# A change to a kernel

A Trainium2 kernel in raw Bass. Each change is traced through the code before it is run; then its result is given, and at the end why.

## The inputs

From the reference program:

~~~python
kernel_name = 'mk_prb_d1_jaxref_r8_c0c512'
~~~

The reference program's inputs, by name, type and shape:

~~~text
L0_attn_hidden_states: float32 [2, 512, 512]
L0_attn_qkv_w: float32 [12288, 512]
L0_attn_out_w: float32 [512, 4096]
L0_attn_gate_w: float32 [4096, 512]
L0_attn_norm_w: float32 [4096]
L0_ffn_W_base: float32 [512, 512]
L0_ffn_b_base: float32 [512]
L0_ffn_W_router: float32 [8, 512]
L0_ffn_A: float32 [8, 16, 512]
L0_ffn_B: float32 [8, 512, 16]
~~~

## The kernel

This version passes the check below. Parts that the changes do not touch are left out, as marked.

~~~python
from contextlib import ExitStack
import concourse.bass as bass
from concourse import mybir
F32 = mybir.dt.float32
F32R = mybir.dt.float32r
ALU = mybir.AluOpType
ACT = mybir.ActivationFunctionType
AX = mybir.AxisListType
P = 128
BATCH, SEQ, HID = 2, 512, 512
HEADS, D = 32, 128
KC = HID // P
TB = SEQ // P
NTB = BATCH * TB
GH = 2
GROUPS = HEADS // GH
EXPERTS, RANK, TOP_K = 8, 16, 2
ER = EXPERTS * RANK
# ... lines 19 to 22 left out
STEPS = 8
UNITS = 8
V1, V2, QK1, QK2, G23, QK3, QK0, G01 = range(UNITS)
LAST = -UNITS
# ... lines 27 to 29 left out
UNIT_OF_HEAD = (LAST + QK0, QK1, QK2, QK3)
# ... lines 31 to 33 left out
ROW = {"p": 0, "r": 0, "q": 1, "x": 1}
COL = {"p": 0, "r": 1, "q": 0, "x": 1}
BANK_AT = {(0, 0): "p", (0, 1): "r", (1, 0): "q", (1, 1): "x"}
HALF = 2 * P
G_AT = (0, 1, 2, 0, 2, 1, 0, 2)
G_FREE = (-4, 0, 0, 4, 4, 8, 8, 12)
SLOPES = tuple(2.0 ** (-8.0 / HEADS * (h + 1)) * (1.0 - 1 / (32 - 1 + 1e-5) + 1e-5) for h in range(HEADS))
def at_least(eng, sem, value):
    if isinstance(value, int) and value <= 0:
        return
    eng.wait_ge(sem, value)
def unit(g, i):
    return UNITS * g + i
def ev(g, i):
    return 6 * g + EV[i]
# ... lines 49 to 56 left out
def build(nc, x, w_chunks, norm_w, a_router, b_base, slopes, out):
# ... lines 58 to 63 stand in the diff
        def sb(name, shape, dt=F32, at=ctx):
            return at.enter_context(nc.sbuf_tensor(name, shape, dt))
        def bank(name, n=1):
# ... lines 67 to 73 stand in the diff
            near = [sb(f"near{i}", [P, HEADS // 2, 2 * P], at=early) for i in range(2)]
# ... lines 75 to 84 left out
        sum_sq = sb("sum_sq", [P, BATCH, SEQ])
# ... lines 86 to 106 stand in the diff
                q_hi[b] = sb(f"q_hi{b}", [P, SEQ], F32R, within)
                q_lo[b] = sb(f"q_lo{b}", [P, SEQ], F32R, within)
                k_hi[b] = sb(f"k_hi{b}", [P, 2, P], F32R, within)
# ... lines 110 to 114 left out
        with ExitStack() as before:
# ... lines 116 to 122 left out
            sb("between", [P, 480], at=before)
            h_keep = sb("h_keep", [P, NTB, ER + EXPERTS], at=before)
            rank, hot1, hot2, sm = (sb(f"sm{i}", [P, NTB, EXPERTS], at=before) for i in range(4))
# ... lines 126 to 131 stand in the diff
                for b in range(BATCH):
                    v_hi[r, b] = sb(f"v_hi{r}{b}", [P, 2, 256], F32R, within)
                    v_lo[r, b] = sb(f"v_lo{r}{b}", [P, 2, 256], F32R, within)
                    v_01[r, b] = sb(f"v_01{r}{b}", [P, 2, 256], at=within)
                    v_3[r, b] = sb(f"v_3{r}{b}", [P, 256], at=within)
            p_hi = sb("p_hi", [P, 2, HALF], F32R, within)
            p_lo = sb("p_lo", [P, 2, HALF], F32R, within)
            p_odd = sb("p_odd", [P, 2, P], at=within)
            g_hi = [sb(f"g_hi{i}", [P, SEQ], F32R, within) for i in range(3)]
# ... lines 141 to 146 stand in the diff
            bt_hi = sb("bt_hi", [P, HID], F32R, after)
            bt_lo = sb("bt_lo", [P, HID], F32R, after)
            base_b = sb("base_b", [P, HID], at=after)
# ... lines 150 to 156 left out
        score = bank("score", 2)
        side = bank("side")[:, 0, :]
        att = bank("att")[:, 0, :]
# ... lines 160 to 175 left out
        first_silu, first_high, first_low, first_gate = sem("first_silu"), sem("first_high"), sem("first_low"), sem("first_gate")
        t1_made, t2_made, t3_made, t4_made = sem("t1_made"), sem("t2_made"), sem("t3_made"), sem("t4_made")
        t_hi_done, t_lo_done = sem("t_hi_done"), sem("t_lo_done")
        h_ready, h_kept, route, route_act, hw_done = sem("h_ready"), sem("h_kept"), sem("route"), sem("route_act"), sem("hw_done")
        hw_turned, hwt_done = sem("hw_turned"), sem("hwt_done")
        combos, wohi, wolo = sem("combos"), sem("wohi"), sem("wolo")
        whi = {j: sem(f"whi{j}") for j in range(1, 5)}
        wlo = {j: sem(f"wlo{j}") for j in range(1, 5)}
        m_done = {m: sem(f"m{m}_done") for m in range(1, 8)}
        m1_copied, u2_made, u2_copied, u3_copied = sem("m1_copied"), sem("u2_made"), sem("u2_copied"), sem("u3_copied")
        c22_made, c12_made = sem("c22_made"), sem("c12_made")
        silued = {c: sem(f"silued_{c}") for c in "pqrx"}
        high = {c: sem(f"high_{c}") for c in "pqrx"}
# ... lines 189 to 196 stand in the diff
        hwhi_done, hwlo_done, bthi_done, btlo_done = sem("hwhi_done"), sem("hwlo_done"), sem("bthi_done"), sem("btlo_done")
        rms_ready, result_done, scaled = sem("rms_ready"), sem("result_done"), sem("scaled")
        e_ready, e_added, part_done = sem("e_ready"), sem("e_added"), sem("part_done")
        root_done = [sem(f"root_done{b}") for b in range(BATCH)]
        last_out, last_done = sem("last_out"), sem("last_done")
# ... lines 202 to 212 left out
        def _(sp):
# ... lines 214 to 222 left out
            def load_near(head):
                at_least(sp, odd_masked, 2 * head)
                at_least(sp, masked, 2 * head)
                sp.dma_start(table[:], near_dram[bass.ds(head, 1)].rearrange("a p n -> (a p) n")).then_inc(near_in, 16)
# ... lines 227 to 232 stand in the diff
                sp.dma_start(acc[:, t, :], x_tok[:, t, :]).then_inc(x_in[t], 16)
            load_rows(0, 0, 3)
            for t in range(TB, NTB):
# ... lines 236 to 238 left out
            sp.dma_start(slope[:], slopes.rearrange("(a h) -> a h", a=1).to_broadcast([P, HEADS])).then_inc(slope_in, 16)
            sp.dma_start(norm[:], norm_w).then_inc(norm_in, 16)
# ... lines 241 to 243 left out
            for i in range(2):
# ... lines 245 to 247 left out
                sp.wait_ge(near_made, HEADS // 2 * (i + 1))
                sp.dma_start(near_dram[HEADS // 2 * i:HEADS // 2 * (i + 1)].rearrange("h p n -> p h n"), near[i][:]).then_inc(near_out, 16)
            sp.wait_ge(near_out, 32)
# ... lines 251 to 266 stand in the diff
                sp.wait_ge(wolo, 2 * g + 1)
# ... lines 268 to 270 left out
                    load_base(1, FFN_W[0], FFN_W[2])
# ... lines 272 to 277 stand in the diff
                    sp.wait_ge(hw_out, 16)
# ... lines 279 to 284 left out
                if final:
# ... lines 286 to 293 stand in the diff
                    unit_taken(g, G01)
# ... lines 295 to 301 left out
            sp.wait_ge(att_ready, STEPS * (SGS - 1) + 4)
            sp.dma_start(base_b[:], b_base.rearrange("(a h) -> a h", a=1).to_broadcast([P, HID])).then_inc(bias_in, 16)
            for b in range(BATCH):
                sp.wait_ge(cross_ready, STEPS * SGS - 1 + b)
# ... lines 306 to 532 left out
        def _(act):
# ... lines 534 to 536 left out
            def copy(out_, in_, **kw):
                return act.activation(out_, in_, ACT.Copy, **kw)
            def units(g):
# ... lines 540 to 559 left out
                def before(i, b):
                    return STEPS * g + 2 * (HEAD_OF[i] - 1) + b + 1
                def silu(i, c):
                    b = COL[c]
                    made(i, c)
                    if i == V1:
                        at_least(act, att_ready, STEPS * (g - 1) + 4 * ROW[c] + 2 + b + 1)
                        to, of = v_01[ROW[c], b][:, :, :].rearrange("p t n -> p (t n)"), banks[c]
# ... lines 568 to 573 stand in the diff
                        to = of = banks[c]
                    act.activation(to, of, ACT.Silu).then_inc(silued[c], 1)
                def whole(i, c):
# ... lines 577 to 581 left out
                    else:
                        act.wait_ge(silued[c], ev(g, i) + 1)
# ... lines 584 to 616 left out
            def body(g, first=False, final=False):
# ... lines 618 to 647 left out
                def out_weight(k):
# ... lines 649 to 652 left out
                    copy(wo_hi[:, :, :].rearrange("p a n -> p (a n)"), raw[0][:, :, :].rearrange("p a n -> p (a n)")).then_inc(wohi, 1)
                def probs(s):
                    N = STEPS * g + s
                    act.wait_ge(odd_masked, N + 1)
                    act.wait_ge(masked, N + 1)
                    at_least(act, att_ready, N)
# ... lines 659 to 669 stand in the diff
                    at_least(act, cross_ready, N)
                    copy(state_hi[:], side[:, HALF:HALF + D]).then_inc(shi_done, 1)
                def squares(s):
                    if first and s < 0:
                        return
                    N = STEPS * g + s
                    act.wait_ge(att_whole, N + 1)
                    at_least(act, summed, N)
                    act.activation(square[:], att, ACT.Square).then_inc(squared, 1)
                def gated_hi(s):
                    if first and s < 0:
                        return
                    N = STEPS * g + s
# ... lines 683 to 685 left out
                if final:
# ... lines 687 to 716 left out
                    hi(V2, "x")
# ... lines 718 to 723 stand in the diff
                    weight(QK1, 4)
                    gated_hi(0)
# ... lines 726 to 732 stand in the diff
                    whole(QK1, "p")
# ... lines 734 to 754 left out
                    weight(G23, 2)
# ... lines 756 to 761 stand in the diff
                    gated_hi(2)
                    silu(QK2, "x")
# ... lines 764 to 770 stand in the diff
                    weight(QK3, 3)
# ... lines 772 to 776 left out
                    whole(QK2, "r")
# ... lines 778 to 783 stand in the diff
                    gated_hi(3)
# ... lines 785 to 791 left out
                    copy_u2(QK3)
# ... lines 793 to 799 stand in the diff
                    weight(G01, 2)
# ... lines 801 to 818 left out
                    keys(6)
                    copy_u2(QK0)
                    gated_hi(5)
# ... lines 822 to 831 stand in the diff
                    copy_u2(G01)
# ... lines 833 to 869 left out
                hi(V2, "x")
# ... lines 871 to 876 stand in the diff
                weight(QK1, 4)
                gated_hi(0)
# ... lines 879 to 885 stand in the diff
                whole(QK1, "p")
# ... lines 887 to 907 left out
                weight(G23, 2)
# ... lines 909 to 914 stand in the diff
                gated_hi(2)
                silu(QK2, "x")
# ... lines 917 to 923 stand in the diff
# ... lines 924 to 930 left out
# ... lines 931 to 936 stand in the diff
# ... lines 937 to 943 left out
# ... lines 944 to 950 stand in the diff
# ... lines 951 to 975 left out
# ... lines 976 to 987 stand in the diff
# ... lines 988 to 1109 left out
        def _(dve):
# ... lines 1111 to 1131 left out
                def make_c22(i):
                    n = unit(g, i)
                    dve.wait_ge(m_done[5], n + 1)
                    dve.wait_ge(u3_copied, n + 1)
                    dve.tensor_tensor(xs[:], br, xs[:], ALU.add).then_inc(c22_made, 1)
# ... lines 1137 to 1141 left out
                def lo(i, c):
                    dve.wait_ge(high[c], ev(g, i) + 1)
                    r, b = ROW[c], COL[c]
                    if i == V1:
                        low, whole, high_ = v_lo[r, b][:, 0, :], v_01[r, b][:, 0, :], v_hi[r, b][:, 0, :]
                    elif i == V2:
                        low, whole, high_ = v_lo[r, b][:, 1, :], banks[c][:, 0:256], v_hi[r, b][:, 1, :]
                    elif r == 1:
                        low, whole, high_ = k_lo[b][:], even(k_all[b][:]), k_hi[b][:]
                    else:
                        low, whole, high_ = q_lo[b][:], banks[c], q_hi[b][:]
                    dve.tensor_tensor(low, whole, high_.bitcast(F32), ALU.subtract).then_inc(free[c], 1)
                return make_u2, make_c22, make_c12, lo
            def body(g, first=False, final=False):
# ... lines 1156 to 1159 left out
                def make_c22(i):
                    if not (first and i < 0):
                        make_c22_(i)
# ... lines 1163 to 1165 left out
                def lo(i, c):
                    if not (first and i < 0):
                        lo_(i, c)
                def take_fades():
                    if first:
# ... lines 1171 to 1176 stand in the diff
                    dve.wait_ge(near_in, 16 * (4 * g + s // 2) + 16)
                    at_least(dve, att_ready, N)
                    dve.tensor_tensor(p_odd[:], score[:, :, HALF:HALF + P], table[:, 0:P].unsqueeze(1).to_broadcast([P, 2, P]),
# ... lines 1180 to 1182 left out
                def probs_lo(s):
                    dve.wait_ge(phi_done, STEPS * g + s + 1)
                    dve.tensor_tensor(p_lo[:], score[:, :, 0:HALF], p_hi[:].bitcast(F32), ALU.subtract).then_inc(plo_done, 1)
# ... lines 1186 to 1190 left out
                def fade_cross(s):
                    N = STEPS * g + s
                    dve.wait_ge(cross_ready, N + 1)
                    dve.wait_ge(fade_in, 16 * (4 * g + s // 2) + 16)
                    dve.tensor_tensor(cross[:], side[:, 0:HALF], fade[:], ALU.mult).then_inc(cross_made, 1)
# ... lines 1196 to 1302 left out
                def last_result(t):
# ... lines 1304 to 1307 left out
                    for i, cols in enumerate((slice(0, 256), slice(256, HID)) if t == TB - 1 else (slice(0, HID),)):
# ... lines 1309 to 1314 stand in the diff
# ... lines 1315 to 1320 left out
# ... lines 1321 to 1335 stand in the diff
# ... lines 1336 to 1340 left out
# ... lines 1341 to 1350 stand in the diff
# ... lines 1351 to 1353 left out
# ... lines 1354 to 1382 stand in the diff
# ... lines 1383 to 1385 left out
# ... lines 1386 to 1393 stand in the diff
                    make_c12(QK3)
# ... lines 1395 to 1414 stand in the diff
# ... lines 1415 to 1418 left out
# ... lines 1419 to 1425 stand in the diff
                    mean_square(0, 0)
# ... lines 1427 to 1432 stand in the diff
# ... lines 1433 to 1449 left out
# ... lines 1450 to 1455 stand in the diff
# ... lines 1456 to 1461 left out
# ... lines 1462 to 1476 stand in the diff
# ... lines 1477 to 1481 left out
# ... lines 1482 to 1491 stand in the diff
# ... lines 1492 to 1494 left out
# ... lines 1495 to 1523 stand in the diff
# ... lines 1524 to 1526 left out
# ... lines 1527 to 1534 stand in the diff
                make_c12(QK3)
# ... lines 1536 to 1556 stand in the diff
# ... lines 1557 to 1560 left out
# ... lines 1561 to 1570 stand in the diff
                make_c22(G01)
# ... lines 1572 to 1580 left out
            part = (range(2), range(2, TB), range(TB, NTB))
# ... lines 1582 to 1654 left out
        def _(pe):
            def three(out_, a_hi, a_lo, b_hi, b_lo, start, stop):
                pe.matmul(out_, a_hi, b_hi, start=start, stop=False, skip_group_check=True)
                pe.matmul(out_, a_hi, b_lo, start=False, stop=False, skip_group_check=True)
                return pe.matmul(out_, a_lo, b_hi, start=False, stop=stop, skip_group_check=True)
# ... lines 1660 to 1662 left out
            def product(g, i, m, by_token=False, base=False):
# ... lines 1664 to 1679 left out
                if by_token:
                    for t in range(2):
                        tok = slice((2 * pair + t) * P, (2 * pair + t + 1) * P)
                        for kc in range(2):
                            mm = three(banks[b][:, t * 256:t * 256 + 256], hi[:, kc, tok], lo[:, kc, tok],
                                       w_hi[kc][:, wi, :], w_lo[kc][:, wi, :], fresh and t == 0 and kc == 0, kc == 1)
                else:
                    for kc in range(2):
                        w = slice(kc * P, kc * P + P)
                        mm = three(banks[b], w_hi[i % 2][:, wi, w], w_lo[i % 2][:, wi, w], hi[:, kc, :], lo[:, kc, :],
                                   fresh and kc == 0, kc == 1)
                mm.then_inc(m_done[m], 1)
            def body(g, first=False, final=False):
                def prod(i, *ms):
                    for m in ms:
                        if first and i == V1:
                            if m == 5:
                                pe.wait_ge(first_gate, 3)
# ... lines 1698 to 1704 stand in the diff
                        at_least(pe, free[c], n + 1)
                    if first and s == 0:
# ... lines 1707 to 1730 stand in the diff
                                       skip_group_check=True)
                    mm.then_inc(state_made, 1)
                def inter(s):
                    N, b = STEPS * g + s, s % 2
                    pe.wait_ge(slo_done, N + 1)
                    three(side[:, 0:HALF], state_hi[:], state_lo[:], q_hi[b][:, HALF:], q_lo[b][:, HALF:], True, True).then_inc(cross_ready, 1)
                def attend(s):
                    N = STEPS * g + s
                    b, r = s % 2, s // 4
                    pe.wait_ge(odd_masked, N + 1)
                    pe.wait_ge(plo_done, N + 1)
# ... lines 1742 to 1752 stand in the diff
                    at_least(pe, hwt_done, b)
                    for t in range(TB):
                        mm = pe.transpose(outp[:, t * P:t * P + P], h_keep[:, b * TB + t, 0:ER], ident[:])
                    mm.then_inc(hw_turned, 1)
                def output(*ts):
                    for t in ts:
# ... lines 1759 to 1767 left out
                        last = t - 12 if final else -1
# ... lines 1769 to 1778 left out
                        for cols in (slice(0, 256), slice(256, HID)) if last == TB - 1 else (slice(0, HID),):
# ... lines 1780 to 1782 left out
                            for h in range(2):
                                s = (2 * pair + h) * 2 + b
                                mm = three(to[:, cols], g_hi[G_AT[s]][:, tok], g_lo[G_AT[s]][:, tok], wo_hi[:, h, cols], wo_lo[:, h, cols],
                                           h == 0, h == 1)
                            mm.then_inc(out_ready if last < 0 else last_out, 1)
                def more_experts(u):
# ... lines 1789 to 1791 left out
                    for t in range(2):
                        mm = expert(score[:, u, t * 256:t * 256 + 256], TB + 2 * u + t, 1, t == 0)
                    mm.then_inc(e_ready, 1)
                def rms(b, n):
                    pe.wait_ge(summed, STEPS * SGS - 1 + b)
                    pe.wait_ge(cross_made, STEPS * SGS)
                    if n == 1:
                        pe.wait_ge(pow_ready, 4)
                    for t in range(TB):
                        mm = pe.matmul(side[:, TB * b + t:TB * b + t + 1], sum_sq[:, b, t * P:t * P + P], ones[:],
                                       start=True, stop=True, skip_group_check=True)
                    mm.then_inc(rms_ready, 1)
# ... lines 1804 to 1850 stand in the diff
# ... lines 1851 to 1853 left out
# ... lines 1854 to 1869 stand in the diff
                    output(6)
                    inter(5)
# ... lines 1872 to 1878 stand in the diff
                    prod(QK0, 5, 7)
                    inter(6)
# ... lines 1881 to 1887 stand in the diff
                    inter(7)
# ... lines 1889 to 1901 left out
# ... lines 1902 to 1953 stand in the diff
# ... lines 1954 to 1956 left out
# ... lines 1957 to 1972 stand in the diff
                output(6)
                inter(5)
# ... lines 1975 to 1981 stand in the diff
                prod(QK0, 5, 7)
                inter(6)
# ... lines 1984 to 1990 stand in the diff
                prod(G01, 1)
                inter(7)
# ... lines 1993 to 1999 left out
            def turn_tokens(t):
# ... lines 2001 to 2003 left out
                for c in range(KC):
                    mm = pe.transpose(turn[t % 4][:, c * P:(c + 1) * P], acc[:, t, c * P:(c + 1) * P], ident[:])
                mm.then_inc(turned, 1)
            def router(t):
                pe.wait_ge(xt_done, max(t, TB + t // 3) + 1)
                at = t % 3 * (ER + EXPERTS)
# ... lines 2010 to 2119 left out
~~~

## The check

Each version is built for the chip and then run in the instruction-level simulator with its race detector on. The run must end, and the outputs must be finite and agree with the reference within bounds. A version can fail by a data race, a semaphore race, a deadlock, NaN or inf, wrong values, a read of memory that it has not written, or a refusal by the build. The simulator fills memory that was never written with NaN and refuses most reads of bytes that still belong to an earlier tile.

## Change 1, to the kernel above

~~~diff
--- before.py
+++ after.py
@@ -58,6 +58,7 @@
     x_tok = x.rearrange("b (t p) c -> p (b t) c", p=P)
     out_tok = out.rearrange("b (t p) c -> p (b t) c", p=P)
     near_dram = nc.dram_tensor("near_dram", (HEADS, P, 2 * P), F32, kind="Internal").ap()
+    keys_dram = nc.dram_tensor("keys_dram", (2, P, D // 32, 64), F32, kind="Internal").ap()
     hw_dram = nc.dram_tensor("hw_dram", (P, NTB * P), F32, kind="Internal").ap()
     ctx = ExitStack()
     with ctx:
@@ -67,7 +68,8 @@
             return ctx.enter_context(nc.psum_tensor(name, [P, n, 512], F32))
         def sem(name):
             return ctx.enter_context(nc.semaphore(name))
-        sb("pad", [P, 96])
+        k_fade = sb("k_fade", [P, 2, HEADS])
+        rs = sb("rs", [P, 4, NTB])
         b_hi = sb("b_hi", [P, 3, 2, SEQ], F32R)
         b_lo = sb("b_lo", [P, 3, 2, SEQ], F32R)
         with ExitStack() as early:
@@ -86,21 +88,11 @@
         square = sb("square", [P, SEQ])
         table = sb("table", [P, HALF])
         fade = sb("fade", [P, HALF])
+        k_blocks = sb("k_blocks", [P, HALF])
         keys_t = sb("keys_t", [P, 2, D])
         state_hi = sb("state_hi", [P, D], F32R)
         state_lo = sb("state_lo", [P, D], F32R)
         cross = sb("cross", [P, HALF])
-        ident = sb("ident", [P, P])
-        ones = sb("ones", [P, 1])
-        slope = sb("slope", [P, HEADS])
-        places = sb("places", [P, 2])
-        k_fade = sb("k_fade", [P, 2, HEADS])
-        norm = sb("norm", [P, HEADS])
-        half_norm = sb("half_norm", [P, HEADS])
-        norm_now = sb("norm_now", [P, 4])
-        k_fade_now = sb("k_fade_now", [P, 2, 4])
-        minus_half = sb("minus_half", [P, NTB])
-        rs = sb("rs", [P, 4, NTB])
         q_hi, q_lo, k_hi, k_lo, q_odd, k_all, y = ([None] * BATCH for _ in range(7))
         for b in range(BATCH):
             with ExitStack() as within:
@@ -126,6 +118,8 @@
             top1, top2, pick, gap = (sb(f"sm1_{i}", [P, NTB], at=before) for i in range(4))
             stats = sb("stats", [P, NTB, 6], at=before)
             mean_var = sb("mean_var", [P, NTB, 2], at=before)
+            norm = sb("norm", [P, HEADS], at=before)
+            ident = sb("ident", [P, P], at=before)
         with ExitStack() as within:
             v_hi, v_lo, v_01, v_3 = ({} for _ in range(4))
             for r in range(2):
@@ -141,6 +135,13 @@
             g_lo = [sb(f"g_lo{i}", [P, SEQ], F32R, within) for i in range(3)]
             wo_hi = sb("wo_hi", [P, 2, HID], F32R, within)
             wo_lo = sb("wo_lo", [P, 2, HID], F32R, within)
+            ones = sb("ones", [P, 1], at=within)
+            slope = sb("slope", [P, HEADS], at=within)
+            places = sb("places", [P, 2], at=within)
+            half_norm = sb("half_norm", [P, HEADS], at=within)
+            norm_now = sb("norm_now", [P, 4], at=within)
+            k_fade_now = sb("k_fade_now", [P, 2, 4], at=within)
+            minus_half = sb("minus_half", [P, NTB], at=within)
         with ExitStack() as after:
             hw_hi = sb("hw_hi", [P, NTB * P], F32R, after)
             hw_lo = sb("hw_lo", [P, NTB * P], F32R, after)
@@ -189,8 +190,8 @@
         free = {c: sem(f"free_{c}") for c in "pqrx"}
         scored, odd_masked, masked, phi_done, plo_done = (
             sem(n) for n in ("scored", "odd_masked", "masked", "phi_done", "plo_done"))
-        k_turned, k_faded, fades_now, state_made, shi_done, slo_done = (
-            sem(n) for n in ("k_turned", "k_faded", "fades_now", "state_made", "shi_done", "slo_done"))
+        k_turned, keys_out, keys_in, k_faded, fades_now, state_made, shi_done, slo_done = (
+            sem(n) for n in ("k_turned", "keys_out", "keys_in", "k_faded", "fades_now", "state_made", "shi_done", "slo_done"))
         cross_ready, cross_made, att_whole = sem("cross_ready"), sem("cross_made"), sem("att_whole")
         att_ready, squared, summed, gated_done = sem("att_ready"), sem("squared"), sem("summed"), sem("gated_done")
         ghi_done, glo_done, out_ready, acc_done = sem("ghi_done"), sem("glo_done"), sem("out_ready"), sem("acc_done")
@@ -227,6 +228,15 @@
             def load_fade(head):
                 at_least(sp, cross_made, 2 * head)
                 sp.dma_start(fade[:], near_dram[bass.ds(head, 1), 0:1].rearrange("a p n -> (a p) n").to_broadcast([P, HALF])).then_inc(fade_in, 16)
+            def move_keys(g, s):
+                sp.wait_ge(k_turned, STEPS * g + s + 1)
+                for i in range(D // 32):
+                    sp.dma_start(keys_dram[s % 2, :, i, :].rearrange("(j t) n -> t j n", j=4),
+                                 k_blocks[32 * i:32 * i + 32, :].rearrange("t (j n) -> t j n", j=4)).then_inc(keys_out, 16)
+                sp.wait_ge(keys_out, 64 * (STEPS * g + s + 1))
+                at_least(sp, state_made, STEPS * g + s)
+                for a in range(2):
+                    sp.dma_start(keys_t[:, a, :].rearrange("p (i c) -> p i c", c=32), keys_dram[s % 2, :, :, 32 * a:32 * a + 32]).then_inc(keys_in, 16)
             def unit_taken(g, i):
                 sp.wait_ge(wlo[3], unit(g, i) + 1)
             for t in (0, 2):
@@ -251,16 +261,20 @@
             load_near(0)
             load_fade(0)
             def body(g, first=False, final=False):
+                move_keys(g, 0)
                 unit_taken(g, V1)
                 load_rows(0, 20 * g + 5, 20 * g + 6)
                 unit_taken(g, V2)
                 load_rows(1, 20 * g + 10, 20 * g + 12)
+                move_keys(g, 1)
                 load_near(4 * g + 1)
                 unit_taken(g, QK1)
                 load_rows(0, 20 * g + 8, 20 * g + 9)
                 load_fade(4 * g + 1)
                 unit_taken(g, QK2)
                 load_rows(1, 20 * g + 13, 20 * g + 17)
+                move_keys(g, 2)
+                move_keys(g, 3)
                 if first:
                     sp.wait_ge(hwt_done, 2)
                     sp.dma_start(hw_dram, hw_t).then_inc(hw_out, 16)
@@ -272,6 +286,7 @@
                 else:
                     load_rows(1, 20 * g + 20, 20 * g + 22)
                 load_near(4 * g + 2)
+                move_keys(g, 4)
                 load_fade(4 * g + 2)
                 unit_taken(g, QK3)
                 if final:
@@ -286,8 +301,11 @@
                     load_base(1, FFN_W[1], FFN_W[3])
                 else:
                     load_rows(1, 20 * g + 23, 20 * g + 27)
+                move_keys(g, 5)
                 load_near(4 * g + 3)
+                move_keys(g, 6)
                 load_fade(4 * g + 3)
+                move_keys(g, 7)
                 if not final:
                     sp.wait_ge(wolo, 2 * g + 2)
                     load_v(0, 0, 20 * g + 21, 20 * g + 31, 3)
@@ -568,6 +586,7 @@
                     elif i == V2:
                         to = of = banks[c][:, 0:256]
                     elif ROW[c] == 1:
+                        at_least(act, scored, before(i, b))
                         at_least(act, k_turned, before(i, b))
                         to, of = k_all[b][:], banks[c]
                     else:
@@ -659,11 +678,10 @@
                     copy(p_hi[:], score[:, :, 0:HALF]).then_inc(phi_done, 1)
                 def keys(s):
                     N, h = STEPS * g + s, s // 2
-                    act.wait_ge(k_turned, N + 1)
+                    act.wait_ge(keys_in, 32 * (N + 1))
                     act.wait_ge(fades_now, g + 1)
-                    at_least(act, state_made, N)
-                    copy(keys_t[:, 0, :], side[:, 0:P], scale=k_fade_now[:, 0, h:h + 1])
-                    copy(keys_t[:, 1, :], side[:, P:HALF], scale=k_fade_now[:, 1, h:h + 1]).then_inc(k_faded, 1)
+                    copy(keys_t[:, 0, :], keys_t[:, 0, :], scale=k_fade_now[:, 0, h:h + 1])
+                    copy(keys_t[:, 1, :], keys_t[:, 1, :], scale=k_fade_now[:, 1, h:h + 1]).then_inc(k_faded, 1)
                 def state_high(s):
                     N = STEPS * g + s
                     act.wait_ge(state_made, N + 1)
@@ -718,6 +736,7 @@
                     weight(QK1, 3)
                     silu(V2, "r")
                     whole(V2, "r")
+                    keys(1)
                     squares(0)
                     copy_m1(QK1)
                     hi(V2, "r")
@@ -726,7 +745,6 @@
                     copy_u2(QK1)
                     weight(QK2, 3)
                     probs(1)
-                    keys(1)
                     silu(QK1, "p")
                     copy_u3(QK1)
                     state_high(1)
@@ -756,6 +774,7 @@
                     copy_u3(QK2)
                     whole(QK2, "p")
                     weight(G23, 4)
+                    keys(3)
                     squares(2)
                     hi(QK2, "p")
                     silu(QK2, "q")
@@ -764,7 +783,6 @@
                     hi(QK2, "q")
                     hi(QK2, "x")
                     probs(3)
-                    keys(3)
                     weight(QK3, 1)
                     copy_m1(G23)
                     state_high(3)
@@ -778,6 +796,7 @@
                     weight(QK3, 4)
                     hi(QK2, "r")
                     squares(3)
+                    keys(4)
                     hw_high()
                     copy_u3(G23)
                     gate(G23, "x")
@@ -793,7 +812,6 @@
                     silu(QK3, "p")
                     whole(QK3, "p")
                     probs(4)
-                    keys(4)
                     copy_u3(QK3)
                     state_high(4)
                     weight(G01, 1)
@@ -822,10 +840,10 @@
                     out_weight(1)
                     state_high(6)
                     copy_u3(QK0)
+                    keys(7)
                     squares(6)
                     gated_hi(6)
                     probs(7)
-                    keys(7)
                     state_high(7)
                     copy_m1(G01)
                     squares(7)
@@ -871,6 +889,7 @@
                 weight(QK1, 3)
                 silu(V2, "r")
                 whole(V2, "r")
+                keys(1)
                 squares(0)
                 copy_m1(QK1)
                 hi(V2, "r")
@@ -879,7 +898,6 @@
                 copy_u2(QK1)
                 weight(QK2, 3)
                 probs(1)
-                keys(1)
                 silu(QK1, "p")
                 copy_u3(QK1)
                 state_high(1)
@@ -909,6 +927,7 @@
                 copy_u3(QK2)
                 whole(QK2, "p")
                 weight(G23, 4)
+                keys(3)
                 squares(2)
                 hi(QK2, "p")
                 silu(QK2, "q")
@@ -917,7 +936,6 @@
                 hi(QK2, "q")
                 hi(QK2, "x")
                 probs(3)
-                keys(3)
                 weight(QK3, 1)
                 copy_m1(G23)
                 state_high(3)
@@ -931,6 +949,7 @@
                 weight(QK3, 4)
                 hi(QK2, "r")
                 squares(3)
+                keys(4)
                 copy_u3(G23)
                 gate(G23, "x")
                 gated_hi(3)
@@ -944,7 +963,6 @@
                 silu(QK3, "p")
                 whole(QK3, "p")
                 probs(4)
-                keys(4)
                 copy_u3(QK3)
                 state_high(4)
                 weight(G01, 1)
@@ -976,12 +994,12 @@
                 whole(QK0, "p")
                 copy_u3(QK0)
                 hi(QK0, "p")
+                keys(7)
                 squares(6)
                 silu(QK0, "q")
                 gated_hi(6)
                 hi(QK0, "q")
                 probs(7)
-                keys(7)
                 silu(QK0, "x")
                 weight(NEXT + V1, 1)
                 hi(QK0, "x")
@@ -1171,6 +1189,16 @@
                         dve.wait_ge(near_made, HEADS + 2)
                     at_least(dve, k_faded, STEPS * g)
                     dve.tensor_copy(k_fade_now[:], k_fade[:, :, bass.ds(4 * g, 4)]).then_inc(fades_now, 1)
+                def turn_keys(s):
+                    N, b = STEPS * g + s, s % 2
+                    if first and s < 2:
+                        dve.wait_ge(first_silu, {0: 2, 1: 4}[b])
+                    else:
+                        u = UNIT_OF_HEAD[s // 2]
+                        dve.wait_ge(silued["qx"[b]], ev(g, u) + 1)
+                    at_least(dve, keys_out, 64 * N)
+                    dve.transpose(k_blocks[:, :].rearrange("p (j a c) -> p j a c", a=2, c=32),
+                                  k_all[b][:, 0:HALF].rearrange("p (a j c) -> p j a c", a=2, c=32)).then_inc(k_turned, 1)
                 def mask(s):
                     N = STEPS * g + s
                     dve.wait_ge(scored, N + 1)
@@ -1309,6 +1337,7 @@
                         dve.wait_ge(last_out, t + i + 1)
                         combined(TB + t, (bq if cols.start else last_bank[t])[:, cols], acc[:, TB + t, cols], cols).then_inc(last_done, 1)
                 if final:
+                    turn_keys(0)
                     take_fades()
                     make_c12(LAST + G01)
                     make_u2(V1)
@@ -1321,15 +1350,16 @@
                     add_out(-4)
                     lo(V1, "x")
                     lo(V1, "r")
+                    turn_keys(1)
                     make_u2(V2)
                     add_out(-3)
                     state_low(0)
                     lo(V2, "p")
-                    fade_cross(0)
                     make_c22(V2)
                     make_c12(V2)
                     lo(V2, "q")
                     lo(V2, "x")
+                    fade_cross(0)
                     add_cross(0)
                     gate_att(0)
                     make_u2(QK1)
@@ -1341,10 +1371,11 @@
                     state_low(1)
                     make_c22(QK1)
                     lo(QK1, "p")
-                    fade_cross(1)
                     lo(QK1, "q")
+                    turn_keys(2)
                     make_c12(QK1)
                     lo(QK1, "x")
+                    fade_cross(1)
                     add_cross(1)
                     gate_att(1)
                     mask(2)
@@ -1354,29 +1385,32 @@
                     add_out(-1)
                     gated_lo(1)
                     state_low(2)
+                    turn_keys(3)
+                    make_c22(QK2)
                     fade_cross(2)
-                    make_c22(QK2)
                     add_cross(2)
                     gate_att(2)
                     lo(QK2, "p")
                     mask(3)
                     gated_lo(2)
                     lo(QK2, "q")
+                    turn_keys(4)
                     lo(QK2, "x")
                     probs_lo(3)
                     make_c12(QK2)
                     state_low(3)
                     add_out(0)
                     make_u2(G23)
-                    fade_cross(3)
                     add_out(1)
                     lo(QK2, "r")
+                    fade_cross(3)
                     add_cross(3)
                     gate_att(3)
                     add_out(2)
                     make_c22(G23)
                     add_out(3)
                     gated_lo(3)
+                    turn_keys(5)
                     make_c12(G23)
                     add_out(4)
                     make_u2(QK3)
@@ -1386,8 +1420,8 @@
                     state_low(4)
                     make_c22(QK3)
                     mask(5)
+                    lo(QK3, "p")
                     fade_cross(4)
-                    lo(QK3, "p")
                     add_cross(4)
                     gate_att(4)
                     probs_lo(5)
@@ -1395,20 +1429,22 @@
                     gated_lo(4)
                     lo(QK3, "x")
                     lo(QK3, "q")
+                    turn_keys(6)
                     state_low(5)
                     add_out(6)
+                    lo(QK3, "r")
                     fade_cross(5)
-                    lo(QK3, "r")
                     add_cross(5)
                     gate_att(5)
                     mask(6)
                     make_u2(QK0)
                     probs_lo(6)
+                    turn_keys(7)
                     gated_lo(5)
                     add_out(7)
                     state_low(6)
+                    make_c22(QK0)
                     fade_cross(6)
-                    make_c22(QK0)
                     add_cross(6)
                     gate_att(6)
                     add_base(QK0, "p")
@@ -1419,7 +1455,6 @@
                     make_c12(QK0)
                     state_low(7)
                     add_out(8)
-                    fade_cross(7)
                     add_base(QK0, "r")
                     add_experts(0)
                     add_base(QK0, "x")
@@ -1427,6 +1462,7 @@
                     add_out(9)
                     make_u2(G01)
                     add_experts(1)
+                    fade_cross(7)
                     add_cross(7)
                     gate_att(7)
                     inverse_root(0, 0)
@@ -1450,6 +1486,7 @@
                     last_result(2)
                     last_result(3)
                     return
+                turn_keys(0)
                 take_fades()
                 make_c12(LAST + G01)
                 make_u2(V1)
@@ -1462,15 +1499,16 @@
                 add_out(-4)
                 lo(V1, "x")
                 lo(V1, "r")
+                turn_keys(1)
                 make_u2(V2)
                 add_out(-3)
                 state_low(0)
                 lo(V2, "p")
-                fade_cross(0)
                 make_c22(V2)
                 make_c12(V2)
                 lo(V2, "q")
                 lo(V2, "x")
+                fade_cross(0)
                 add_cross(0)
                 gate_att(0)
                 make_u2(QK1)
@@ -1482,10 +1520,11 @@
                 state_low(1)
                 make_c22(QK1)
                 lo(QK1, "p")
-                fade_cross(1)
                 lo(QK1, "q")
+                turn_keys(2)
                 make_c12(QK1)
                 lo(QK1, "x")
+                fade_cross(1)
                 add_cross(1)
                 gate_att(1)
                 mask(2)
@@ -1495,29 +1534,32 @@
                 add_out(-1)
                 gated_lo(1)
                 state_low(2)
+                turn_keys(3)
+                make_c22(QK2)
                 fade_cross(2)
-                make_c22(QK2)
                 add_cross(2)
                 gate_att(2)
                 lo(QK2, "p")
                 mask(3)
                 gated_lo(2)
                 lo(QK2, "q")
+                turn_keys(4)
                 lo(QK2, "x")
                 probs_lo(3)
                 make_c12(QK2)
                 state_low(3)
                 add_out(0)
                 make_u2(G23)
-                fade_cross(3)
                 add_out(1)
                 lo(QK2, "r")
+                fade_cross(3)
                 add_cross(3)
                 gate_att(3)
                 add_out(2)
                 make_c22(G23)
                 add_out(3)
                 gated_lo(3)
+                turn_keys(5)
                 make_c12(G23)
                 add_out(4)
                 make_u2(QK3)
@@ -1527,8 +1569,8 @@
                 state_low(4)
                 make_c22(QK3)
                 mask(5)
+                lo(QK3, "p")
                 fade_cross(4)
-                lo(QK3, "p")
                 add_cross(4)
                 gate_att(4)
                 probs_lo(5)
@@ -1536,21 +1578,23 @@
                 gated_lo(4)
                 lo(QK3, "x")
                 lo(QK3, "q")
+                turn_keys(6)
                 state_low(5)
                 add_out(6)
+                lo(QK3, "r")
                 fade_cross(5)
-                lo(QK3, "r")
                 add_cross(5)
                 gate_att(5)
                 mask(6)
                 make_u2(QK0)
                 probs_lo(6)
+                turn_keys(7)
                 gated_lo(5)
                 add_out(7)
                 state_low(6)
-                fade_cross(6)
                 make_c22(QK0)
                 lo(QK0, "p")
+                fade_cross(6)
                 add_cross(6)
                 gate_att(6)
                 mask(7)
@@ -1561,10 +1605,10 @@
                 add_out(8)
                 lo(QK0, "x")
                 state_low(7)
-                fade_cross(7)
                 make_u2(G01)
                 add_out(9)
                 lo(QK0, "r")
+                fade_cross(7)
                 add_cross(7)
                 gate_att(7)
                 add_out(10)
@@ -1698,7 +1742,7 @@
                             if m == 7 or m == 4:
                                 pe.wait_ge(t_lo_done, 3 if m == 7 else 4)
                         product(g, i, m, by_token=i in (V1, V2) or (final and i >= QK0), base=final and i >= QK0)
-                def scores(s):
+                def scores(s, with_state=False):
                     N = STEPS * g + s
                     b, n = s % 2, unit(g, UNIT_OF_HEAD[s // 2])
                     for c in ("p", "q") if b == 0 else ("r", "x"):
@@ -1707,24 +1751,22 @@
                         pe.wait_ge(h_kept, 3)
                     at_least(pe, plo_done, N)
                     for a in range(2):
-                        three(score[:, a, 0:HALF], k_hi[b][:, a, :], k_lo[b][:, a, :], q_hi[b][:, a * HALF:a * HALF + HALF],
-                              q_lo[b][:, a * HALF:a * HALF + HALF], True, False)
-                        mm = pe.matmul(score[:, a, HALF:HALF + P], k_all[b][:, a * HALF + P:a * HALF + HALF], q_odd[b][:, a, :],
-                                       start=False, stop=True, skip_group_check=True)
+                        pe.matmul(score[:, a, HALF:HALF + P], k_all[b][:, a * HALF + P:a * HALF + HALF], q_odd[b][:, a, :],
+                                  start=True, stop=False, skip_group_check=True)
+                    if with_state:
+                        state(s)
+                    for a in range(2):
+                        mm = three(score[:, a, 0:HALF], k_hi[b][:, a, :], k_lo[b][:, a, :], q_hi[b][:, a * HALF:a * HALF + HALF],
+                                   q_lo[b][:, a * HALF:a * HALF + HALF], False, True)
                     mm.then_inc(scored, 1)
-                def turn_keys(s):
-                    N, b = STEPS * g + s, s % 2
-                    at_least(pe, cross_made, N)
-                    if first and s == 0:
-                        pe.wait_ge(first_gate, TB)
-                    for t in range(2):
-                        mm = pe.transpose(side[:, t * P:t * P + P], k_all[b][:, t * P:t * P + P], ident[:])
-                    mm.then_inc(k_turned, 1)
                 def head_cols(s):
                     return slice(s // 2 % 2 * D, s // 2 % 2 * D + D)
                 def state(s):
                     N, b, r = STEPS * g + s, s % 2, s // 4
                     pe.wait_ge(k_faded, N + 1)
+                    at_least(pe, cross_made, N)
+                    if first and s == 0:
+                        pe.wait_ge(first_gate, TB)
                     pe.wait_ge(free[BANK_AT[r, b]], unit(g, V1) + 1)
                     for t in range(2):
                         mm = pe.matmul(side[:, HALF:HALF + D], keys_t[:, t, :], v_01[r, b][:, t, head_cols(s)], start=t == 0, stop=t == 1,
@@ -1742,11 +1784,17 @@
                     at_least(pe, glo_done, N)
                     pe.wait_ge(free[BANK_AT[r, b]], unit(g, V2) + 1)
                     e = head_cols(s)
+                    def part(a, v, p, last=False):
+                        return pe.matmul(att[:, a * HALF:a * HALF + HALF], v[r, b][:, a, e], p[:, a, :], start=a == 0 and v is v_hi and p is p_hi,
+                                         stop=last, skip_group_check=True)
+                    part(0, v_hi, p_hi)
+                    part(1, v_hi, p_hi)
                     for a in range(2):
-                        three(att[:, a * HALF:a * HALF + HALF], v_hi[r, b][:, a, e], v_lo[r, b][:, a, e], p_hi[:, a, :], p_lo[:, a, :],
-                              a == 0, False)
-                        mm = pe.matmul(att[:, a * HALF + P:a * HALF + HALF], (v_01[r, b][:, 1, e], v_3[r, b][:, e])[a], p_odd[:, a, :],
-                                       start=False, stop=a == 1, skip_group_check=True)
+                        pe.matmul(att[:, a * HALF + P:a * HALF + HALF], (v_01[r, b][:, 1, e], v_3[r, b][:, e])[a], p_odd[:, a, :],
+                                  start=False, stop=False, skip_group_check=True)
+                    for a in range(2):
+                        part(a, v_hi, p_lo)
+                        mm = part(a, v_lo, p_hi, True)
                     mm.then_inc(att_ready, 1)
                 def turn_hw(b):
                     pe.wait_ge(hw_done, b + 1)
@@ -1804,47 +1852,42 @@
                 if final:
                     prod(V1, 6, 1, 5)
                     scores(0)
-                    turn_keys(0)
                     prod(V1, 7, 2, 4, 3)
                     output(-4)
                     prod(V2, 1, 6)
                     output(-3)
                     state(0)
                     prod(V2, 2, 7)
+                    prod(V2, 5, 4, 3)
                     inter(0)
-                    prod(V2, 5, 4, 3)
                     attend(0)
                     prod(QK1, 1, 6)
                     output(-2)
-                    scores(1)
-                    turn_keys(1)
+                    scores(1, with_state=True)
                     prod(QK1, 2, 7)
-                    state(1)
                     prod(QK1, 5, 4)
+                    prod(QK1, 3)
                     inter(1)
-                    prod(QK1, 3)
                     attend(1)
                     prod(QK2, 1)
                     scores(2)
-                    turn_keys(2)
                     prod(QK2, 6)
                     output(-1)
                     state(2)
                     prod(QK2, 2, 5)
+                    prod(QK2, 7)
                     inter(2)
-                    prod(QK2, 7)
                     attend(2)
                     prod(QK2, 4)
                     scores(3)
-                    turn_keys(3)
                     prod(QK2, 3)
                     prod(G23, 1)
                     state(3)
                     output(0)
                     prod(G23, 6)
-                    inter(3)
                     prod(G23, 2)
                     output(1)
+                    inter(3)
                     attend(3)
                     prod(G23, 7)
                     output(2)
@@ -1854,16 +1897,13 @@
                     prod(QK3, 1)
                     output(4)
                     prod(QK3, 6, 2)
-                    scores(4)
-                    turn_keys(4)
+                    scores(4, with_state=True)
                     output(5)
                     prod(QK3, 7)
-                    state(4)
                     prod(QK3, 5)
                     scores(5)
                     inter(4)
                     attend(4)
-                    turn_keys(5)
                     prod(QK3, 3, 4)
                     state(5)
                     prod(QK0, 1)
@@ -1872,7 +1912,6 @@
                     attend(5)
                     scores(6)
                     prod(QK0, 6)
-                    turn_keys(6)
                     output(7)
                     prod(QK0, 2)
                     state(6)
@@ -1881,7 +1920,6 @@
                     attend(6)
                     prod(QK0, 4)
                     scores(7)
-                    turn_keys(7)
                     prod(QK0, 3)
                     state(7)
                     output(8)
@@ -1902,52 +1940,46 @@
                     return
                 if first:
                     scores(0)
-                    turn_keys(0)
                     prod(V1, 1, 6, 5)
                 else:
                     prod(V1, 6, 1, 5)
                     scores(0)
-                    turn_keys(0)
                 prod(V1, 7, 2, 4, 3)
                 output(-4)
                 prod(V2, 1, 6)
                 output(-3)
                 state(0)
                 prod(V2, 2, 7)
+                prod(V2, 5, 4, 3)
                 inter(0)
-                prod(V2, 5, 4, 3)
                 attend(0)
                 prod(QK1, 1, 6)
                 output(-2)
-                scores(1)
-                turn_keys(1)
+                scores(1, with_state=True)
                 prod(QK1, 2, 7)
-                state(1)
                 prod(QK1, 5, 4)
+                prod(QK1, 3)
                 inter(1)
-                prod(QK1, 3)
                 attend(1)
                 prod(QK2, 1)
                 scores(2)
-                turn_keys(2)
                 prod(QK2, 6)
                 output(-1)
                 state(2)
                 prod(QK2, 2, 5)
+                prod(QK2, 7)
                 inter(2)
-                prod(QK2, 7)
                 attend(2)
                 prod(QK2, 4)
                 scores(3)
-                turn_keys(3)
                 prod(QK2, 3)
                 prod(G23, 1)
                 state(3)
                 output(0)
                 prod(G23, 6)
-                inter(3)
                 prod(G23, 2)
                 output(1)
+                inter(3)
                 attend(3)
                 prod(G23, 7)
                 output(2)
@@ -1957,16 +1989,13 @@
                 prod(QK3, 1)
                 output(4)
                 prod(QK3, 6, 2)
-                scores(4)
-                turn_keys(4)
+                scores(4, with_state=True)
                 output(5)
                 prod(QK3, 7)
-                state(4)
                 prod(QK3, 5)
                 scores(5)
                 inter(4)
                 attend(4)
-                turn_keys(5)
                 prod(QK3, 3, 4)
                 state(5)
                 prod(QK0, 1)
@@ -1975,7 +2004,6 @@
                 attend(5)
                 scores(6)
                 prod(QK0, 6)
-                turn_keys(6)
                 output(7)
                 prod(QK0, 2)
                 state(6)
@@ -1984,7 +2012,6 @@
                 attend(6)
                 prod(QK0, 4)
                 scores(7)
-                turn_keys(7)
                 prod(QK0, 3)
                 output(8)
                 state(7)
~~~

### Trace

1. Hunks in order.
   - `keys_dram` added (DRAM, two slots).
   - `pad` (96 floats) becomes `k_fade` (64) + `rs` (32). `k_blocks` (256) is added. `norm` and `ident` move to `before`; `ones`, `slope`, `places`, `half_norm`, `norm_now`, `k_fade_now` and `minus_half` move to the end of `within`.
   - Semaphores `keys_out` and `keys_in` added.
   - SP: `move_keys`, eight calls per group.
   - ACT: `silu` into `k_all` also waits `scored`. `keys` waits `keys_in` and scales `keys_t` in place. `keys(1, 3, 4, 7)` are issued earlier.
   - DVE: `turn_keys` by block transpose. `fade_cross` calls are issued later, in both bodies.
   - PE: `scores` runs its odd product first and can hold `state`. PE `turn_keys` is removed. `state` takes over its `cross_made` and `first_gate` waits. `attend` is reordered and `inter(0..3)` moved.

2. Key layout. The Trainium skill's Vector page gives DVE transpose as independent 32x32 blocks. So `k_blocks[32i+t, j, a, c] = k_all[32i+c, 128a+32j+t]`. The store puts this at `keys_dram[32j+t, i, 32a+c]`, and the load puts it at `keys_t[32j+t, a, 32i+c]`. That is token `128a+32j+t`, channel `32i+c`: the old transpose exactly. Shapes are 32x4x64 and 128x4x32.

3. Counts of the key path. Four stores of 16 give 64 per step and two loads give 32. `sp.wait_ge(keys_out, 64 * (STEPS * g + s + 1))` and `act.wait_ge(keys_in, 32 * (N + 1))` need the full sums. Can step N+2 overwrite its DRAM slot while step N is still being loaded? `move_keys` of N+1 waits `state_made` N+1. That follows `state(N)`, `k_faded` and `keys_in` of N. Closed. `k_blocks` is rewritten only after `keys_out` 64*N, and `keys_t` is reloaded only after `state_made` N.

4. `k_all` reuse. DVE reads it in `turn_keys` and PE reads it in `scores`. The overwriting `silu` waits both `scored` and `k_turned`. For QK2, b=0, `before` is 8g+3 if its head is 2, which is after step 2. Closed.

5. PSUM groups. In `scores`, the odd product has `start=True` on bank a, columns 256:384. The skill's PSUM page says this clears the whole bank's bits, so the first of `three` on columns 0:256 overwrites and later ones add. Correct. `attend`: `part(0, v_hi, p_hi)` clears, `part(1, v_hi, p_hi)` overwrites its clear columns, and all later parts add. Correct.

6. The `side` bank. `state(N)` waits `cross_made` N, so `fade_cross(N-1)` has finished reading. `inter` waits `slo_done` N+1, so the state readers are done. No new collision appears.

7. Space. Removed from the main list after `early`: 128+1+32+2+64+32+32+4+8+8+32 = 343; added 256; net -87. `within` gains 1+32+2+32+4+8+8 = 87. Its end does not move. Whether `ident` in `before` survives until `turn_hw` depends on lines 116 to 122 and 1759 to 1767, which are left out.

8. Waits inside `scores(1, with_state=True)`. `state(1)` needs `keys(1)`, hence `move_keys(g, 1)`, which needs `state(0)` and DVE `turn_keys(1)`. All are issued ahead: ACT places `keys(1)` before `squares(0)`, and DVE places `turn_keys(1)` before `make_u2(V2)`. No cycle. For step 4, ACT runs `keys(4)` after `squares(3)`, and PE `attend(3)` precedes `scores(4, ...)`. SP runs `move_keys(4)` after `load_near(4g+2)`, which needs masks up to step 3. No cycle is visible.

9. Later `fade_cross` in the middle steps. `fade_cross(3)` now follows `add_out(1)` and `lo(QK2, "r")`. PE issues `output(1)` before `inter(3)`, so `add_out(1)` can finish. `lo(QK2, "r")` already preceded `add_cross(3)`. Could `prod(G23, 2)`, now ahead of `inter(3)`, need bank r while r's high part waits for `inter(3)`? `make_c22` reads `br` after `m_done[5]`, which suggests product 5 as the user of r, and 5 is issued later. No cycle is shown, though `product`'s bank lines are left out.

10. The end of the non-final body. `fade_cross(7)` follows `make_u2(G01)`, `add_out(9)` and `lo(QK0, "r")`. None of these is printed with a need for `cross_made` of step 7.

11. The end of the final body. Old DVE order: `add_out(8)`, `fade_cross(7)`, `add_base(QK0, "r")`, `add_experts(0)`, `add_base(QK0, "x")`, `mean_square(0, 0)`. The new order drops `fade_cross(7)` there and places it after `mean_square(0, 0)`, `add_out(9)`, `make_u2(G01)` and `add_experts(1)`. Does anything in between need its increment?

12. PE `rms(b, n)` prints `pe.wait_ge(summed, STEPS * SGS - 1 + b)` and `pe.wait_ge(cross_made, STEPS * SGS)`. It then writes sums of `sum_sq` against `ones` into `side[:, TB * b + t:...]` and increments `rms_ready`. Taking SGS as the group count, as `att_ready, STEPS * (SGS - 1) + 4` in SP suggests, `cross_made` has one increment per step. Its value 8*SGS comes only from the final group's `fade_cross(7)`; before it the count is 8*SGS-1.

13. `mean_square(0, 0)` takes the same pair (b, n) and sits ahead of `inverse_root(0, 0)`. Its body lies in lines 1196 to 1302, left out. The printed producer of per-token sums of squares is `rms`, signalled by `rms_ready`. For b = 0, `summed` at 8*SGS-1 covers step 6, so the old position, before `gate_att(7)`, fits a consumer of `rms(0, 0)`: the only thing then needed from step 7 was `fade_cross(7)`, which stood ahead.

14. With the new order, DVE stands at `mean_square(0, 0)` for `rms_ready` 1. PE stands at `rms(0, 0)` for `cross_made` 8*SGS. DVE would raise it only in `fade_cross(7)`, later in its own queue. DVE is strict FIFO on the skill's page, so nothing overtakes. No other printed instruction increments `cross_made`. The ring closes on every schedule.

15. Weighing. Data layout, counts, DRAM slots and PSUM bits close. The placement of `ident` is open because its neighbours are left out. The certain-looking fault is the final body's `fade_cross(7)` behind `mean_square(0, 0)`: the run should stop in the last group, DVE and PE waiting on each other. The inference that `mean_square` waits on `rms_ready` is an unseen link. Forecast: a deadlock.

Verdict before the run: it deadlocks (chance of passing: 17 in 100).

### Result

The version deadlocked.

~~~text
DeadlockException: Deadlock detected!
simulate(): machine quiescent with 24 timeline(s) still parked — deadlock:
  Core 0: DVE waits for PE, PE waits for DVE.
  The program has branches, so an instruction said to be still to come may never run.
  Core 0: DVE is stuck at I-4411 (TensorScalarPtr, kernel.py:1318): rms_ready (Sem223) is 0 and must be >= 1. PE I-7590 (Matmult, kernel.py:1849) would add 1, but comes 3 instructions after I-7587, where PE is stuck; 1 more instruction would add to it.
  Core 0: PE is stuck at I-7587 (Matmult, kernel.py:1849): cross_made (Sem209) is 63 and must be >= 64. DVE I-4422 (TensorTensor, kernel.py:1223) would add 1, but comes 7 instructions after I-4411, where DVE is stuck.
  Core 0: ACT is stuc
~~~

## Trying a fix

Steps 11 to 14 hold: DVE stands at `rms_ready` 0 of 1 and PE at `cross_made` 63 of 64; the increment comes 7 instructions behind DVE's stop. `fade_cross(7)` must precede `mean_square(0, 0)`; its old place also precedes `add_experts(0)`, whose waits are unprinted.

~~~diff
--- before.py
+++ after.py
@@ -1456,4 +1456,5 @@
                     state_low(7)
                     add_out(8)
+                    fade_cross(7)
                     add_base(QK0, "r")
                     add_experts(0)
@@ -1463,5 +1464,4 @@
                     make_u2(G01)
                     add_experts(1)
-                    fade_cross(7)
                     add_cross(7)
                     gate_att(7)
~~~

`fade_cross(7)` needs `inter(7)`, which PE has already issued where it stops at `rms`. It then supplies 64 before DVE asks for `rms_ready`, as in the passing kernel. Counts and space stay the same, and the non-final body prints no such wait. The remaining risk is a fault in the last group's tail that the stop hid, such as the reuse of bytes under `ones`; that seems small, since seven groups have run. Chance of passing: 88 in 100.

The patched version passed the check.

The run confirms that the ring is gone and that no fault was hidden behind it under this check; the patched version was not run on a chip. The patch cures the fault and gives up only the later place of `fade_cross(7)` in the final body; the non-final body keeps it. Directly before `mean_square(0, 0)` is another likely place, untested. The call `inter(7)` is printed in the final body; the `rms` call that follows it is in left-out lines 1889 to 1901, and the passing run bears that order out.

## Why change 1 failed

The deciding rule comes from the code and a skill page: a wait whose remaining increment lies behind it in its own queue, through another engine's wait, cannot be met, and the Trainium skill's PSUM page calls the VectorE queue strict FIFO. Before the change, the call order of `fade_cross(7)` ahead of `mean_square(0, 0)` protected these waits.

A chip would hang too: VectorE cannot overtake, and the TensorE page has matmuls start and complete in program order.

The trace in hindsight. Steps 11 to 14 decided it, and they hold.

Step 13 rested on a guess, since the body of `mean_square` is left out; the message confirms a DVE wait on `rms_ready`, likely in that call. Step 12's assumption about SGS is settled too: 8 * 8 = 64.

Step 7 left `ident` open. The patched version keeps its new place, so the check finds no fault there. Step 9's doubt about the later `fade_cross(3)` closes likewise, because that order stays. Step 10, on the non-final body, rested on left-out bodies; the patched version keeps the late `fade_cross(7)` there and passes, so that position is covered as well.

To carry over. When a call that increments a semaphore is moved later in one engine's queue, list every wait it now stands behind. For each, check whether the engine that must satisfy it first waits for that same increment, directly or through a wait on a further engine, in the final pass separately, where extra consumers such as `rms` appear.
